# A change to a kernel

A Trainium2 kernel in Tile for eight cores. Each change is traced through the code before it is run; then its result is given, and at the end why.

## The inputs

From the reference program:

~~~python
kernel_name = 'mk_conv_seq_d2_conv_nchw256_17440b'
~~~

The reference program's inputs, by name, type and shape, before any split over the cores:

~~~text
x: bfloat16 [2, 256, 64, 64]
L0_conv_w_qkv: bfloat16 [768, 256]
L0_conv_w_proj: bfloat16 [256, 256]
L1_conv_g_w: bfloat16 [256, 256]
L1_conv_g_b: bfloat16 [256]
L1_conv_theta_w: bfloat16 [64, 64]
L1_conv_theta_b: bfloat16 [64]
L1_conv_phi_w: bfloat16 [64, 192]
L1_conv_phi_b: bfloat16 [64]
L1_conv_W_w: bfloat16 [256, 256]
L1_conv_W_b: bfloat16 [256]
L1_conv_bn_gamma: bfloat16 [256]
L1_conv_bn_beta: bfloat16 [256]
L1_conv_bn_mean: bfloat16 [256]
L1_conv_bn_var: bfloat16 [256]
~~~

## The kernel

This version passes the check below.

~~~python
from contextlib import ExitStack
from concourse import bass, mybir
from concourse.libnrt import PhysicalAddress
from concourse.masks import make_identity
from concourse.replica_groups import get_dma_mask_from_physical, logical_to_physical_core_id
BF = mybir.dt.bfloat16
F32 = mybir.dt.float32
I32 = mybir.dt.int32
ACTF = mybir.ActivationFunctionType
ALU = mybir.AluOpType
AX = mybir.AxisListType
ENG = mybir.EngineType
GROUPS = [list(range(8))]
SCALE = 32.0 ** -0.5
PE_COLS = 1360
SAFE = 40.0
SIDE = [(0, 0, 8), (0, 3, 29), (0, 4, 28), (0, 6, 29), (1, 2, 29), (1, 4, 29), (1, 6, 29)]
SIDE_AT = [g + (9 * k) // 2 for g in (7, 25, 43, 59, 93, 111, 129) for k in range(4)]
SUPERS = [[(0, 1, 2), (3, 4, 5), (6, 7)], [(0, 1), (2, 3), (4, 5), (6, 7)]]
def input_shard_spec():
    return {}
class Kernel:
    def __init__(self, tc, ins, outs):
        self.tc, self.nc, self.ins, self.out = tc, tc.nc, ins, outs[0]
        self.owed = 0
        self.cols = 0
    def open_pools(self, stack):
        tc = self.tc
        self.cp = stack.enter_context(tc.sbuf_pool(name="const", bufs=1))
        self.wp = stack.enter_context(tc.sbuf_pool(name="work", bufs=2))
        self.pp = stack.enter_context(tc.sbuf_pool(name="pexp", bufs=5))
        self.ap = stack.enter_context(tc.psum_pool(name="acc", bufs=1))
        self.rp = stack.enter_context(tc.psum_pool(name="scr", bufs=1))
        self.ps = stack.enter_context(ExitStack())
        self.stack = stack
        self.sp = [self.ps.enter_context(tc.psum_pool(name="s0", bufs=1))]
        self.si = 0
    def scr(self, shape, dt=F32):
        return self.rp.tile(shape, dt, tag="scr", name="scr")
    def tail_pool(self):
        self.ps.close()
        self.tp = self.stack.enter_context(self.tc.psum_pool(name="tail", bufs=1))
    def bank(self, i):
        return lambda shape, dt=F32: self.tp.tile(shape, dt, tag=f"b{i}", name=f"b{i}")
    def acc1(self, shape, dt=F32):
        return self.ap.tile(shape, dt, tag="acc", name="acc1")
    def mm(self, out, lhsT, rhs, **kw):
        n = 1
        for d in rhs.shape[1:]:
            n *= d
        self.cols += n * rhs.shape[0] / 128
        self.nc.tensor.matmul(out, lhsT, rhs, **kw)
    def tr(self, out, in_, ident):
        self.cols += in_.shape[0]
        self.nc.tensor.transpose(out, in_, ident)
    def stile(self):
        self.si += 1
        return self.sp[(self.si - 1) % 2].tile([128, 3, 512], F32, tag="s", name="s")
    def ptile(self):
        return self.pp.tile([128, 3, 512], BF, tag="p", name="p")
    def loads(self):
        nc, cp, ins = self.nc, self.cp, self.ins
        x = ins["x"]
        pid = self.pid = nc.sync.partition_id()
        self.xs = [[cp.tile([128, 2, 1024], BF, name=f"x{b}_{j}") for j in range(4)] for b in range(2)]
        xv = [x[b].rearrange("(hf p) h w -> p hf (h w)", hf=2) for b in range(2)]
        def ldx(b, j, lo, hi, eng):
            eng.dma_start(out=self.xs[b][j][:, :, lo:hi], in_=xv[b][:, :, 1024 * j + lo:1024 * j + hi])
        w3 = cp.tile([96, 256], BF, name="w3")
        self.w3 = w3
        wq = ins["L0_conv_w_qkv"].rearrange("(t h r) c -> t h r c", t=3, h=8)
        ldx(0, 0, 0, 512, nc.scalar)
        nc.sync.dma_start(out=w3[:], in_=wq[:, bass.ds(pid, 1), :, :].rearrange("t h r c -> t (h r) c"))
        ldx(0, 0, 512, 1024, nc.sync)
        for j in range(1, 4):
            ldx(0, j, 0, 1024, nc.sync)
        self.vt = cp.tile([13, 128], BF, name="vt")
        for i, nm in enumerate(["g_b", "W_b", "bn_gamma", "bn_beta", "bn_mean", "bn_var"]):
            nc.sync.dma_start(out=self.vt[2 * i:2 * i + 2, :], in_=ins["L1_conv_" + nm].rearrange("(a p) -> a p", a=2))
        nc.sync.dma_start(out=self.vt[12:13, 0:64], in_=ins["L1_conv_phi_b"].rearrange("(a p) -> a p", a=1))
        nc.sync.dma_start(out=self.vt[12:13, 64:128], in_=ins["L1_conv_theta_b"].rearrange("(a p) -> a p", a=1))
        def nat(nm, parts):
            t = cp.tile([128, 2, 256], BF, name="n_" + nm)
            for a in parts:
                nc.sync.dma_start(out=t[:, a], in_=ins[nm].rearrange("(a p) c -> p a c", a=2)[:, a])
            return t
        whole, halves = (slice(0, 2),), (slice(0, 1), slice(1, 2))
        self.wp_n, self.g_n, self.W_n = nat("L0_conv_w_proj", whole), nat("L1_conv_g_w", halves), nat("L1_conv_W_w", halves)
        self.pt_n = cp.tile([128, 256], BF, name="pt_n")
        nc.gpsimd.memset(self.pt_n[:], 0.0)
        nc.sync.dma_start(out=self.pt_n[0:64, 64:256], in_=ins["L1_conv_phi_w"][:, :])
        nc.sync.dma_start(out=self.pt_n[64:128, 0:64], in_=ins["L1_conv_theta_w"][:, :])
        for j in range(4):
            ldx(1, j, 0, 512, nc.sync)
            ldx(1, j, 512, 1024, nc.sync)
        self.xo = [cp.tile([128, 2, 4, 128], BF, name=f"xo{b}") for b in range(2)]
    def load_own(self):
        nc, x = self.nc, self.ins["x"]
        for b in range(2):
            for hf in range(2):
                src = x[b].rearrange("(hf p) h w -> p hf (h w)", hf=2)[:, hf].rearrange("p (e r t) -> p e r t", e=4, r=8)
                nc.sync.dma_start(out=self.xo[b][:, hf, :, :], in_=src[:, :, bass.ds(self.pid, 1), :].rearrange("p e r t -> p e (r t)"))
    def tiles(self):
        cp, nc = self.cp, self.nc
        self.ident = cp.tile([128, 128], BF, name="ident")
        make_identity(nc, self.ident[:])
        T = lambda shape, name, dt=BF: cp.tile(shape, dt, name=name)
        self.wq4 = T([128, 2, 128], "wq4")
        self.wk4 = T([128, 2, 128], "wk4")
        self.wqk = T([128, 2, 64], "wqk")
        self.wvqk = T([128, 2, 96], "wvqk")
        self.QK = [T([128, 2, 4096], f"qk{b}") for b in range(2)]
        self.Q = [t[:, 0, :] for t in self.QK]
        self.K = [t[:, 1, :] for t in self.QK]
        self.V = [T([128, 32, 33], f"v{b}") for b in range(2)]
        for b in range(2):
            nc.gpsimd.memset(self.V[b][:, :, 32:33], 1.0)
        R4 = lambda f: [[f(b, e) for e in range(4)] for b in range(2)]
        self.att_s = R4(lambda b, e: T([128, 8, 32], f"as{b}{e}"))
        self.att_r = R4(lambda b, e: T([128, 8, 32], f"ar{b}{e}"))
        self.kvr = R4(lambda b, e: T([128, 3, 8, 32], f"kv{b}{e}"))
        self.ph3 = T([128, 8, 32], "ph3")
        self.kp = [T([128, 3, 32], f"kp{i}") for i in range(2)]
        self.ones = T([128, 128], "ones")
        nc.gpsimd.memset(self.ones[:], 1.0)
        for i in range(2):
            nc.gpsimd.memset(self.kp[i][64:128, 2, :], 1.0)
        self.gwa = [[T([128, 257], f"gw{b}{kt}") for kt in range(8)] for b in range(2)]
        for b in range(2):
            for kt in range(8):
                nc.gpsimd.memset(self.gwa[b][kt][:, 256:257], 1.0)
        self.x1 = R4(lambda b, e: T([128, 2, 128], f"x1{b}{e}"))
        self.th = [T([128, 512], f"th{b}") for b in range(2)]
        for b in range(2):
            nc.gpsimd.memset(self.th[b][64:128, :], 0.0)
        self.osb = R4(lambda b, e: T([128, 2, 128], f"osb{b}{e}"))
        self.fin = [T([128, 8, 256], f"fin{e}") for e in range(4)]
        self.ost = [[T([128, 1024], f"ost{q}{h}") for h in range(2)] for q in range(4)]
        self.xt = [T([128, 2, 128], f"xt{q}") for q in range(4)]
        self.yold = [T([128, 257], f"yo{q}") for q in range(4)]
        self.mx = [T([128, 4, 4], f"mx{b}", F32) for b in range(2)]
        self.nrm = T([128, 2, 8], "nrm", F32)
        nc.gpsimd.memset(self.nrm[:], 0.0)
        self.pend = []
        self.attx = T([128, 32, 33], "attx")
        nc.gpsimd.memset(self.attx[:], 0.0)
    def prep_qkv(self):
        nc = self.nc
        warm = self.cp.tile([128, 512], BF, name="warm")
        self.warm = warm
        nc.vector.memset(warm[:], 0.0)
        wps = self.ap.tile([128, 512], F32, tag="acc", name="wps")
        for _ in range(8):
            self.mm(wps[:], warm[:, 0:128], warm[:], start=True, stop=True)
        ps = self.scr([128, 2, 96], BF)
        for hf in range(2):
            self.tr(ps[:, hf, :], self.w3[:, 128 * hf:128 * hf + 128], self.ident[0:96, 0:96])
        self.mm(wps[:], warm[:, 0:128], warm[:], start=True, stop=True)
        for w4, o in ((self.wk4, 32), (self.wq4, 0)):
            nc.vector.tensor_copy(
                out=w4[:].rearrange("p c (r d) -> p c r d", r=4),
                in_=ps[:, :, o:o + 32].unsqueeze(2).to_broadcast([128, 2, 4, 32]))
        nc.vector.tensor_copy(out=self.wvqk[:, :, 0:32], in_=ps[:, :, 64:96])
        nc.vector.tensor_copy(out=self.wvqk[:, :, 32:96], in_=ps[:, :, 0:64])
        nc.vector.tensor_copy(out=self.wqk[:], in_=ps[:, :, 0:64])
    def prep_rest(self):
        nc, cp = self.nc, self.cp
        T = lambda shape, name, dt=BF: cp.tile(shape, dt, name=name)
        vT = T([128, 13], "vT", F32)
        self.vT = vT
        ps = self.scr([128, 16], BF)
        self.tr(ps[:, 0:13], self.vt[:, :], self.ident[0:13, 0:13])
        nc.vector.tensor_copy(out=vT[:], in_=ps[:, 0:13])
        gb = T([128, 2], "gb16")
        nc.vector.tensor_copy(out=gb[:], in_=ps[:, 0:2])
        self.wpT, self.gT, self.WsT = T([128, 2, 256], "wpT"), T([128, 2, 256], "gT"), T([128, 2, 256], "WsT")
        def transposed(dst, src):
            ps = self.scr([128, 2, 256], BF)
            for ch in range(2):
                for oh in range(2):
                    self.tr(ps[:, ch, 128 * oh:128 * oh + 128], src[:, oh, 128 * ch:128 * ch + 128], self.ident[:])
            nc.vector.tensor_copy(out=dst[:], in_=ps[:])
        s = T([128, 2], "s_bn", F32)
        half = T([128, 2], "half", F32)
        nc.gpsimd.memset(half[:], -0.5)
        nc.vector.tensor_scalar(out=s[:], in0=vT[:, 10:12], scalar1=1e-5, scalar2=None, op0=ALU.add)
        nc.gpsimd.tensor_tensor(out=s[:], in0=s[:], in1=half[:], op=ALU.pow)
        for dst, src in ((self.wpT, self.wp_n), (self.gT, self.g_n)):
            yield
            transposed(dst, src)
        yield
        nc.vector.tensor_tensor(out=s[:], in0=s[:], in1=vT[:, 4:6], op=ALU.mult)
        tb = T([128, 2], "tb", F32)
        self.tb = tb
        nc.vector.tensor_tensor(out=tb[:], in0=vT[:, 2:4], in1=vT[:, 8:10], op=ALU.subtract)
        nc.vector.tensor_tensor(out=tb[:], in0=tb[:], in1=s[:], op=ALU.mult)
        nc.vector.tensor_tensor(out=tb[:], in0=tb[:], in1=vT[:, 6:8], op=ALU.add)
        for oh in range(2):
            nc.vector.tensor_scalar(out=self.W_n[:, oh, :], in0=self.W_n[:, oh, :], scalar1=s[:, oh:oh + 1], scalar2=None, op0=ALU.mult)
        transposed(self.WsT, self.W_n)
        yield
        self.ptT = T([128, 2, 128], "ptT")
        ps = self.scr([128, 2, 128], BF)
        for ch in range(2):
            self.tr(ps[:, ch, :], self.pt_n[:, 128 * ch:128 * ch + 128], self.ident[:])
        nc.vector.tensor_copy(out=self.ptT[:], in_=ps[:])
        yield
        ps = self.scr([128, 2])
        for oh in range(2):
            for ch in range(2):
                self.mm(ps[:, oh:oh + 1], self.WsT[:, ch, 128 * oh:128 * oh + 128], gb[:, ch:ch + 1], start=ch == 0, stop=ch == 1)
        nc.vector.tensor_tensor(out=tb[:], in0=tb[:], in1=ps[:, 0:2], op=ALU.add)
        yield
        self.gwT, self.pwT = T([128, 2, 256], "gwT"), T([128, 2, 128], "pwT")
        for dst, w, n in ((self.gwT, self.gT, 256), (self.pwT, self.ptT, 128)):
            ps = self.scr([128, 2, n])
            for ch in range(2):
                for kh in range(2):
                    self.mm(ps[:, ch, :], self.wp_n[:, kh, 128 * ch:128 * ch + 128], w[:, kh, :], start=kh == 0, stop=kh == 1)
            nc.vector.tensor_copy(out=dst[:], in_=ps[:])
            yield
    def xslice(self, b, j, ch, lo, n):
        return self.xs[b][j // 2][:, ch, 512 * (j % 2) + lo:512 * (j % 2) + lo + n]
    def proj(self, ps, b, j, w):
        for ch in range(2):
            self.mm(ps, w[:, ch, :], self.xslice(b, j, ch, 0, 512), start=ch == 0, stop=ch == 1)
    def do_direct(self, kind, b, j):
        w, dst = (self.wq4, self.Q) if kind == "q" else (self.wk4, self.K)
        ps = self.scr([128, 512])
        self.proj(ps[:], b, j, w)
        self.nc.vector.tensor_copy(out=dst[b][:, 512 * j:512 * j + 512], in_=ps[:])
    def do_qk(self, b, j):
        nc = self.nc
        ps = self.scr([64, 512])
        self.proj(ps[:], b, j, self.wqk)
        cols = slice(512 * j, 512 * j + 512)
        for i in range(2):
            nc.vector.tensor_copy(out=self.QK[b][0:32, i, cols], in_=ps[32 * i:32 * i + 32, :])
        for r in range(1, 4):
            nc.sync.dma_start(out=self.QK[b][32 * r:32 * r + 32, :, cols], in_=self.QK[b][0:32, :, cols])
    def do_v(self, b, j):
        nc, wp = self.nc, self.wp
        ps = self.scr([128, 4, 96])
        for kt in range(4):
            for ch in range(2):
                self.mm(ps[:, kt, :], self.xslice(b, j, ch, 128 * kt, 128), self.wvqk[:, ch, :], start=ch == 0, stop=ch == 1)
        nc.vector.tensor_copy(out=self.V[b][:, 4 * j:4 * j + 4, 0:32], in_=ps[:, :, 0:32])
        qk = wp.tile([128, 4, 64], BF, name="nqk")
        nc.vector.tensor_copy(out=qk[:], in_=ps[:, :, 32:96])
        sq = wp.tile([128, 4, 64], F32, name="nsq")
        nc.vector.tensor_tensor(out=sq[:], in0=qk[:], in1=qk[:], op=ALU.mult)
        self.pend.append((b, sq))
        if len(self.pend) > 1:
            self.norm_max(*self.pend.pop(0))
    def norm_max(self, b, sq):
        nc = self.nc
        n = self.wp.tile([128, 8], F32, name="nsum")
        nc.vector.tensor_reduce(out=n[:].rearrange("p (t i) -> p t i", i=2), in_=sq[:].rearrange("p t (i d) -> p t i d", i=2), axis=AX.X, op=ALU.add)
        nc.vector.tensor_tensor(out=self.nrm[:, b, :], in0=self.nrm[:, b, :], in1=n[:], op=ALU.max)
    def side(self, n):
        nc, wp = self.nc, self.wp
        it = SIDE[n // 4]
        if n % 4 == 0:
            b, c, t = it
            ps = self.scr([128, 128])
            self.mm(ps[:], self.K[b][0:32, 128 * t:128 * t + 128], self.Q[b][0:32, 512 * c + 384:512 * c + 512], start=True, stop=True, tile_position=(0, 0))
            self.sx = wp.tile([128, 128], F32, name="sidex")
            nc.vector.tensor_scalar(out=self.sx[:], in0=ps[:], scalar1=SCALE, scalar2=None, op0=ALU.mult)
            self.sides[it] = wp.tile([128, 128], BF, name="sidep")
        q = slice(32 * (n % 4), 32 * (n % 4) + 32)
        nc.gpsimd.tensor_tensor(out=self.sides[it][:, q], in0=self.euler[:], in1=self.sx[:, q], op=ALU.pow)
    def flag(self):
        nc, wp = self.nc, self.wp
        n16 = wp.tile([128, 4], F32, name="n16", bufs=1)
        while self.pend:
            self.norm_max(*self.pend.pop(0))
        nc.vector.tensor_reduce(out=n16[:].rearrange("p (b i) -> p b i", b=2), in_=self.nrm[:].rearrange("p b (t i) -> p b i t", i=2), axis=AX.X, op=ALU.max)
        nb = wp.tile([128, 4], BF, name="nb", bufs=1)
        nc.vector.tensor_scalar(out=nb[:], in0=n16[:], scalar1=1.01, scalar2=None, op0=ALU.mult)
        ps = self.scr([1, 4, 128], BF)
        for i in range(4):
            self.tr(ps[:, i, :], nb[:, i:i + 1], self.ident[:])
        m = wp.tile([1, 4], F32, name="fm", bufs=1)
        nc.vector.tensor_reduce(out=m[:], in_=ps[:], axis=AX.X, op=ALU.max)
        yield
        pr = wp.tile([1, 2], F32, name="fp", bufs=1)
        mv = m[:].rearrange("p (b i) -> p b i", b=2)
        nc.vector.tensor_tensor(out=pr[:], in0=mv[:, :, 0], in1=mv[:, :, 1], op=ALU.mult)
        ok = wp.tile([1, 2], F32, name="fo", bufs=1)
        nc.vector.tensor_scalar(out=ok[:], in0=pr[:], scalar1=(SAFE / SCALE) ** 2, scalar2=None, op0=ALU.is_le)
        bad = wp.tile([1, 1], F32, name="fb", bufs=1)
        nc.vector.tensor_tensor(out=bad[:], in0=ok[:, 0:1], in1=ok[:, 1:2], op=ALU.mult)
        nc.vector.tensor_scalar(out=bad[:], in0=bad[:], scalar1=-1.0, scalar2=1.0, op0=ALU.mult, op1=ALU.add)
        fi = wp.tile([1, 1], I32, name="fi", bufs=1)
        nc.vector.tensor_copy(out=fi[:], in_=bad[:])
        self.fi = fi
        yield
    def fallback(self, pending):
        nc, tc, wp = self.nc, self.tc, self.wp
        fv = nc.values_load(self.fi[0:1, 0:1], engines=mybir.ALL_ENGINES, min_val=0, max_val=1)
        with tc.If(fv > 0, preferred_fallthrough_block=False):
            for b in range(2):
                with tc.For_i(0, 32) as i:
                    q = self.Q[b][0:32, bass.ds(i * 128, 128)]
                    s, t = self.scr([128, 512]), self.acc1([128, 512])
                    p = wp.tile([128, 2, 512], BF, name="fpe", bufs=1)
                    m = wp.tile([128, 2], F32, name="fmx", bufs=1)
                    ya = wp.tile([128, 33], F32, name="fya", bufs=1)
                    nc.vector.memset(m[:], -3.0e38)
                    nc.vector.memset(ya[:], 0.0)
                    with tc.For_i(0, 8) as k:
                        self.mm(s[:], q, self.K[b][0:32, bass.ds(k * 512, 512)], start=True, stop=True)
                        nc.vector.tensor_reduce(out=m[:, 1:2], in_=s[:], axis=AX.X, op=ALU.max)
                        nc.vector.tensor_tensor(out=m[:, 0:1], in0=m[:, 0:1], in1=m[:, 1:2], op=ALU.max)
                    nc.vector.tensor_scalar(out=m[:, 0:1], in0=m[:, 0:1], scalar1=-SCALE, scalar2=None, op0=ALU.mult)
                    with tc.For_i(0, 8) as k:
                        self.mm(s[:], q, self.K[b][0:32, bass.ds(k * 512, 512)], start=True, stop=True)
                        nc.scalar.activation(out=p[:, 0, :], in_=s[:], func=ACTF.Exp, scale=SCALE, bias=m[:, 0:1])
                        tp = t[:, 0:256].bitcast(BF)
                        pt = p[:, 1, :]
                        for a in range(4):
                            self.tr(tp[:, 128 * a:128 * a + 128], p[:, 0, 128 * a:128 * a + 128], self.ident[:])
                        nc.vector.tensor_copy(out=pt, in_=tp)
                        for a in range(4):
                            self.mm(t[:, 256:289], pt[:, 128 * a:128 * a + 128], self.V[b][:, bass.ds(k * 4 + a, 1), :].rearrange("p a d -> p (a d)"), start=a == 0, stop=a == 3)
                        nc.vector.tensor_tensor(out=ya[:], in0=ya[:], in1=t[:, 256:289], op=ALU.add)
                    r = wp.tile([128, 1], F32, name="fr", bufs=1)
                    nc.vector.reciprocal(r[:], ya[:, 32:33])
                    nc.vector.tensor_scalar(out=self.attx[:, bass.ds(i, 1), 0:32].rearrange("p a d -> p (a d)"), in0=ya[:, 0:32], scalar1=r[:], scalar2=None, op0=ALU.mult)
                if b == 0:
                    for e in range(4):
                        nc.vector.tensor_copy(out=self.att_s[0][e][:], in_=self.attx[:, 8 * e:8 * e + 8, 0:32])
            nc.vector.memset(self.attx[:, :, 32:33], 1.0)
            nc.vector.memset(self.Q[1], 0.0)
            nc.vector.memset(self.V[1][:], 0.0)
            for p in pending:
                nc.vector.memset(p[:], 0.0)
    def evac(self, b, cs, acc):
        nc, wp = self.nc, self.wp
        n = len(cs)
        rc = wp.tile([128, 3, 4], F32, name="rc")
        nc.vector.reciprocal(rc[:, 0:n, :], acc[:, 0:n, :, 32])
        if b == 1:
            e = cs[0] // 2
            dst = self.att_s[b][e][:]
            a8 = acc.rearrange("p c k d -> p (c k) d")[:, 0:8, 0:32]
            r8 = rc[:].rearrange("p c k -> p (c k)")[:, 0:8]
            nc.vector.tensor_tensor(out=dst, in0=a8, in1=r8.unsqueeze(2).to_broadcast([128, 8, 32]), op=ALU.mult)
            self.a2a(b, (e,))
            return
        for i, c in enumerate(cs):
            dst = self.att_s[b][c // 2][:, 4 * (c % 2):4 * (c % 2) + 4, :]
            nc.vector.tensor_tensor(out=dst, in0=acc[:, i, :, 0:32], in1=rc[:, i, :].unsqueeze(2).to_broadcast([128, 4, 32]), op=ALU.mult)
    def a2a(self, b, es):
        cc = self.cc
        sem = self.sem_a[b][es[0]]
        inc = 0
        for e in es:
            inc += cc.remote_dma_broadcast_einops(self.att_r[b][e][:], self.att_s[b][e][:], remote_sem=sem, rearrange="R p S f -> S p R f")
        cc.wait_inc(sem, inc, acquire=[self.att_r[b][e][:] for e in es])
    def flip_att(self, b, e, bank=None):
        nc = self.nc
        ps = (bank or self.scr)([128, 2, 128], BF)
        av = self.att_r[b][e][:].rearrange("p h d -> p (h d)")
        for ch in range(2):
            self.tr(ps[:, ch, :], av[:, 128 * ch:128 * ch + 128], self.ident[:])
        aT = self.wp.tile([128, 2, 128], BF, name="aT")
        nc.vector.tensor_copy(out=aT[:], in_=ps[:])
        return aT
    def projected(self, aT, bank=None):
        ps = (bank or self.scr)([128, 2, 128])
        for oh in range(2):
            for ch in range(2):
                self.mm(ps[:, oh, :], self.wpT[:, ch, 128 * oh:128 * oh + 128], aT[:, ch, :], start=ch == 0, stop=ch == 1)
        return ps
    def conv(self, ps, g, pt, src, first, last):
        for oh in (2, 0, 1):
            for ch in range(2):
                w = g[:, ch, 128 * oh:128 * oh + 128] if oh < 2 else pt[:, ch, :]
                self.mm(ps[:, oh, :], w, src[:, ch, :], start=first and oh == 2 and ch == 0, stop=last and oh == 1 and ch == 1, skip_group_check=True)
    def pool(self, kp, ps, ohs):
        nc = self.nc
        for oh in ohs:
            src = ps[:, oh, :].rearrange("p (r w t) -> p w r t", r=2, t=2)
            if oh < 2:
                nc.vector.tensor_reduce(out=kp[:, oh, :], in_=src, axis=AX.XY, op=ALU.max)
            else:
                phf = self.wp.tile([64, 32], F32, name="phf")
                nc.vector.tensor_reduce(out=phf[:], in_=src[0:64], axis=AX.XY, op=ALU.max)
                nc.vector.tensor_scalar(out=kp[0:64, 2, :], in0=phf[:], scalar1=self.vT[0:64, 12:13], scalar2=None, op0=ALU.add)
    def post(self, b, e):
        nc, wp, cc = self.nc, self.wp, self.cc
        aT = self.flip_att(b, e)
        yield
        x1 = self.x1[b][e]
        ps = self.projected(aT)
        nc.vector.tensor_tensor(out=x1[:], in0=ps[:], in1=self.xo[b][:, :, e, :], op=ALU.add)
        if b == 1:
            for oh in range(2):
                nc.gpsimd.tensor_scalar(out=self.xt[e][:, oh, :], in0=x1[:, oh, :], scalar1=self.tb[:, oh:oh + 1], scalar2=None, op0=ALU.add)
        yield
        ps = self.scr([128, 3, 128])
        self.conv(ps, self.gT, self.ptT, x1, True, True)
        kp = self.kp[e % 2]
        self.pool(kp, ps, (2, 0, 1))
        sem = self.sem_k[b][e]
        inc = cc.remote_dma_broadcast_einops(self.kvr[b][e][:], kp[:], remote_sem=sem, repeat="R p a f -> S p a R f")
        if b == 1:
            cc.wait_inc(sem, inc, acquire=[self.kvr[b][e][:]])
        elif e == 3:
            cc.wait_inc(sem, 4 * inc, acquire=[t[:] for t in self.kvr[b]])
        nc.vector.tensor_scalar(out=self.th[b][0:64, 128 * e:128 * e + 128], in0=ps[64:128, 2, :], scalar1=self.vT[64:128, 12:13], scalar2=None, op0=ALU.add)
        yield
    def post_last(self):
        nc, wp, cc = self.nc, self.wp, self.cc
        b, e = 1, 3
        xo = self.xo[b][:, :, e, :]
        pt = {}
        def st(kt):
            s = self.bank((0, 1, 2, 0, 1, 0)[kt])([128, 384])
            self.mm(s[:], self.phi(b, kt, 128), self.th[b][:, 0:384], start=True, stop=True)
            p = pt[kt] = wp.tile([128, 384], BF, name=f"pre{kt}", bufs=1)
            nc.scalar.activation(out=p[:], in_=s[:], func=ACTF.Exp)
        def pav(q, kts):
            for kt in kts:
                self.mm(y[q][:], pt[kt][:, 128 * q:128 * q + 128], self.gwa[b][kt][:], start=kt == 0, stop=kt == 5)
        for kt in range(3):
            st(kt)
        pp = self.scr([128, 128])
        self.mm(pp[:], self.vt[:, :], self.ident[0:13, 12:13].to_broadcast([13, 128]), start=True, stop=False)
        pg = self.acc1([128, 2, 128])
        def conv(g, ptw, src, first):
            for ch in range(2):
                self.mm(pp[:], ptw[:, ch, :], src[:, ch, :], start=False, stop=not first and ch == 1)
            for oh in range(2):
                for ch in range(2):
                    self.mm(pg[:, oh, :], g[:, ch, 128 * oh:128 * oh + 128], src[:, ch, :], start=first and oh + ch == 0, stop=not first and oh + ch == 2, skip_group_check=True)
        conv(self.gT, self.ptT, xo, True)
        st(3)
        st(4)
        y = [self.bank(3 + q)([128, 257]) for q in range(3)]
        pav(0, (0,))
        aT = self.flip_att(b, e, self.bank(2))
        pav(0, (1,))
        st(5)
        conv(self.gwT, self.pwT, aT, False)
        pav(0, (2,))
        kp = self.kp[e % 2]
        sem, kv = self.sem_k[b][e], self.kvr[b][e]
        win = "p (r w t) -> p w r t"
        nc.vector.tensor_reduce(out=kp[0:64, 2, :], in_=pp[0:64, :].rearrange(win, r=2, t=2), axis=AX.XY, op=ALU.max)
        nc.scalar.copy(out=self.th[b][0:64, 128 * e:128 * e + 128], in_=pp[64:128, :])
        inc = cc.remote_dma_broadcast_einops(self.ph3[:], kp[:, 2, :], remote_sem=sem, repeat="R p f -> S p R f")
        cc.wait_inc(sem, inc, acquire=[self.ph3[:]])
        for oh in range(2):
            nc.vector.tensor_reduce(out=kp[:, oh, :], in_=pg[:, oh, :].rearrange(win, r=2, t=2), axis=AX.XY, op=ALU.max)
        inc = cc.remote_dma_broadcast_einops(kv[:, 0:2], kp[:, 0:2, :], remote_sem=self.sem_g, repeat="R p a f -> S p a R f")
        cc.wait_inc(self.sem_g, inc, acquire=[kv[:, 0:2]])
        pav(0, range(3, 6))
        self.pav, self.ypre, self.aT3 = pav, y, aT
    def residual_last(self, part):
        if part == 0:
            self.rs3 = self.acc1([128, 2, 128])
            self.mm(self.rs3[:], self.ident[:], self.xo[1][:, :, 3, :], start=True, stop=False, skip_group_check=True)
            return
        for oh in range(2):
            for ch in range(2):
                self.mm(self.rs3[:, oh, :], self.wpT[:, ch, 128 * oh:128 * oh + 128], self.aT3[:, ch, :], start=False, stop=oh + ch == 2, skip_group_check=True)
    def phi(self, b, kt, rows):
        return self.kvr[b][kt // 2][0:rows, 2].rearrange("p r k -> p (r k)")[:, 128 * (kt % 2):128 * (kt % 2) + 128]
    def gw(self, b, e, bank=None):
        ps = (bank or self.scr)([128, 2, 256])
        for k in range(2):
            for ch in range(2):
                self.mm(ps[:, k, :], self.kvr[b][e][:, ch].rearrange("p r k -> p (r k)")[:, 128 * k:128 * k + 128], self.WsT[:, ch, :], start=ch == 0, stop=ch == 1)
        return ps
    def l1max(self, b, e, qs, ps):
        nc = self.nc
        for i, q in enumerate(qs):
            self.mm(ps[:, i, :], self.th[b][:, 128 * q:128 * q + 128], self.kvr[b][e][:, 2].rearrange("p r k -> p (r k)"), start=True, stop=True)
        nc.vector.tensor_reduce(out=self.mx[b][:, qs[0]:qs[0] + len(qs), e], in_=ps[:, 0:len(qs), :], axis=AX.X, op=ALU.max)
    def maxes(self, b, e):
        ps = self.gw(b, e)
        for k in range(2):
            self.nc.vector.tensor_copy(out=self.gwa[b][2 * e + k][:, 0:256], in_=ps[:, k, :])
        yield
        todo = [(k, (e,)) for k in range(e)] + [(e, (0, 1)), (e, (2, 3))]
        todo = [(k, tuple(q for q in qs if q <= e)) for k, qs in todo]
        for k, qs in todo:
            if qs:
                self.l1max(b, k, qs, self.scr([128, 2, 256]))
                yield
    def negmax(self, b):
        nc, wp = self.nc, self.wp
        m = wp.tile([128, 4], F32, name="m1")
        nc.vector.tensor_reduce(out=m[:], in_=self.mx[b][:], axis=AX.X, op=ALU.max)
        nm = wp.tile([128, 4], BF, name="nm1")
        nc.vector.tensor_scalar(out=nm[:], in0=m[:], scalar1=-1.0, scalar2=None, op0=ALU.mult)
        yield
        ps = self.scr([128, 512])
        for q in range(4):
            self.mm(ps[64:65, 128 * q:128 * q + 128], nm[:, q:q + 1], self.ident[:], start=True, stop=True)
        nc.vector.tensor_copy(out=self.th[b][64:65, :], in_=ps[64:65, :])
    def send_out(self, b, q):
        cc, sem, nc = self.cc, self.sem_o[b], self.nc
        fin = self.fin[q]
        inc = cc.remote_dma_broadcast_einops(fin[:], self.osb[b][q][:].rearrange("p h t -> p (h t)"), remote_sem=sem, repeat="R p f -> S p R f")
        if q == 3:
            cc.wait_inc(sem, 4 * inc, acquire=[t[:] for t in self.fin])
    def store(self, b, q):
        nc = self.nc
        o = self.xs[b][q]
        fv = self.fin[q][:].rearrange("p r (h t) -> p r h t", h=2)
        ov = self.out[b].rearrange("(oh p) h w -> p oh (h w)", oh=2)
        for oh in range(2):
            nc.vector.tensor_copy(out=o[:, oh, :].rearrange("p (r t) -> p r t", r=8), in_=fv[:, :, oh, :])
            nc.sync.dma_start(out=ov[:, oh, 1024 * q:1024 * q + 1024], in_=o[:, oh, :])
    def l1_s(self, b, s, kts):
        for i, kt in enumerate(kts):
            self.mm(s[:, i, :], self.phi(b, kt, 128), self.th[b][:, :], start=True, stop=True)
    def yav(self, b, y, pt, q, kts):
        for kt in kts:
            self.mm(y, pt[kt][:, 128 * q:128 * q + 128], self.gwa[b][kt][:], start=kt == 0, stop=kt == 7)
    def ynorm(self, y, act):
        nc, wp = self.nc, self.wp
        r = wp.tile([128, 1], F32, name="r1")
        nc.vector.reciprocal(r[:], y[:, 256:257])
        yn = wp.tile([128, 256], BF, name="yn")
        if act:
            nc.scalar.activation(out=yn[:], in_=y[:, 0:256], func=ACTF.Copy, scale=r[:])
        else:
            nc.vector.tensor_scalar(out=yn[:], in0=y[:, 0:256], scalar1=r[:], scalar2=None, op0=ALU.mult)
        return yn
    def yout(self, b, q, yn, yt):
        nc = self.nc
        for oh in range(2):
            self.tr(yt[:, oh, :], yn[:, 128 * oh:128 * oh + 128], self.ident[:])
        for oh in range(2):
            nc.vector.scalar_tensor_tensor(out=self.osb[b][q][:, oh, :], in0=yt[:, oh, :], scalar=self.tb[:, oh:oh + 1], in1=self.x1[b][q][:, oh, :], op0=ALU.add, op1=ALU.add)
        self.send_out(b, q)
    def l1(self, b):
        nc = self.nc
        yield from self.negmax(b)
        yield
        pt = []
        for lo, n in ((0, 3), (3, 3), (6, 2)):
            s, p = self.stile(), self.ptile()
            self.l1_s(b, s, range(lo, lo + n))
            nc.scalar.activation(out=p[:, 0:n, :], in_=s[:, 0:n, :], func=ACTF.Exp)
            self.goal += PE_COLS * n / 3
            pt += [p[:, i, :] for i in range(n)]
            yield
        for q in range(4):
            y = self.scr([128, 257])
            self.yav(b, y[:], pt, q, range(4))
            yield
            self.yav(b, y[:], pt, q, range(4, 8))
            yn = self.ynorm(y, False)
            yield
            self.yout(b, q, yn, self.scr([128, 2, 128], BF))
            yield
        for q in range(4):
            self.store(b, q)
            yield
    def l1_pre(self, b):
        nc, wp = self.nc, self.wp
        m = wp.tile([128, 3], F32, name="m1")
        nc.vector.tensor_reduce(out=m[:], in_=self.mx[b][:, 0:3, 0:3], axis=AX.X, op=ALU.max)
        nm = wp.tile([128, 3], BF, name="nm1")
        nc.vector.tensor_scalar(out=nm[:], in0=m[:], scalar1=-1.0, scalar2=None, op0=ALU.mult)
        yield
        ps = self.scr([128, 512])
        for q in range(3):
            self.mm(ps[64:65, 128 * q:128 * q + 128], nm[:, q:q + 1], self.ident[:], start=True, stop=True)
        nc.vector.tensor_copy(out=self.th[b][64:65, 0:384], in_=ps[64:65, 0:384])
        yield
    def l1_tail(self, b):
        nc, wp = self.nc, self.wp
        th, bank = self.th[b], self.bank
        one = lambda n, shape, dt: [wp.tile(shape, dt, name=f"{n}{q}", bufs=1) for q in range(4)]
        nm, al, junk = one("nmt", [128, 1], F32), one("alt", [128, 1], F32), one("jk", [128, 512], BF)
        dg = one("dg", [128, 128], BF)
        pn, pT = one("pn", [128, 256], BF), one("pT", [128, 256], BF)
        rr, yn = one("rr", [128, 1], F32), one("ynt", [128, 256], BF)
        n3 = wp.tile([128, 2], F32, name="n3", bufs=1)
        p3, p3t = self.ptile(), self.ptile()
        p3f = p3[:].rearrange("p a f -> p (a f)")
        p3tf = p3t[:].rearrange("p a f -> p (a f)")
        P = {}
        def scores(dst, q, src):
            self.mm(dst, th[:, 128 * q:128 * q + 128], src.rearrange("p r k -> p (r k)"), start=True, stop=True)
        def negmax(dst, src, init, q):
            nc.vector.tensor_scalar(out=junk[q][:, 0:src.shape[1]], in0=src, scalar1=-1.0, scalar2=init, op0=ALU.mult, op1=ALU.min, accum_out=dst)
        s3 = [self.acc1([128, 512]), self.scr([128, 256])]
        for e in (2, 0, 1):
            scores(s3[e // 2][:, 256 * (e % 2):256 * (e % 2) + 256], 3, self.kvr[b][e][:, 2])
        def red3(i):
            negmax(n3[:, i:i + 1], s3[i][:], None if i else n3[:, 1:2], 3)
        def exp3(i):
            src, lo, n = [(s3[0][:], 0, 512), (s3[1][:], 512, 256), (P["s", 3], 768, 256)][i]
            nc.scalar.activation(out=p3f[:, lo:lo + n], in_=src, func=ACTF.Exp, bias=nm[3][:])
        def T3(i, bk):
            lo, n = 4 * i, 4
            t = P["t3", i] = bank(bk)([128, 128 * n], BF)
            for k in range(n):
                self.tr(t[:, 128 * k:128 * k + 128], p3f[:, 128 * (lo + k):128 * (lo + k) + 128], self.ident[:])
        def G3(i):
            nc.vector.tensor_copy(out=p3tf[:, 512 * i:512 * i + 512], in_=P["t3", i][:])
        def V3(ks, bk):
            if ks[0] == 0:
                P["y", 3] = bank(bk)([128, 257])
            y = P["y", 3]
            for k in ks:
                self.mm(y[:], p3tf[:, 128 * k:128 * k + 128], self.gwa[b][k][:], start=k == 0, stop=k == 7)
        def yold(q):
            nc.scalar.copy(out=self.yold[q][:], in_=self.ypre[q][:])
        def S(qs, bk):
            t = bank(bk)([128, len(qs), 256])
            for k, q in enumerate(qs):
                P["s", q] = t[:, k, :]
                scores(t[:, k, :], q, self.ph3[:])
        def R(q):
            negmax(nm[q][:], P["s", q], 0.0 if q < 3 else n3[:, 0:1], q)
        def E(q):
            nc.scalar.activation(out=pn[q][:], in_=P["s", q], func=ACTF.Exp, bias=nm[q][:])
        def A(q):
            nc.scalar.activation(out=al[q][:], in_=nm[q][:], func=ACTF.Exp)
        def F(q, bk):
            P["t", q] = bank(bk)([128, 256], BF)
            for k in range(2):
                self.tr(P["t", q][:, 128 * k:128 * k + 128], pn[q][:, 128 * k:128 * k + 128], self.ident[:])
        def G(q):
            nc.vector.tensor_copy(out=pT[q][:], in_=P["t", q][:])
        def D(q):
            nc.vector.tensor_scalar(out=dg[q][:], in0=self.ident[:], scalar1=al[q][:], scalar2=None, op0=ALU.mult)
        def V(q, bk):
            y = P["y", q] = bank(bk)([128, 257])
            self.mm(y[:], dg[q][:], self.yold[q][:], start=True, stop=False)
            for k in range(2):
                self.mm(y[:], pT[q][:, 128 * k:128 * k + 128], self.gwa[b][6 + k][:], start=False, stop=k == 1)
        def C(q):
            nc.vector.reciprocal(rr[q][:], P["y", q][:, 256:257])
        def N(q):
            nc.scalar.activation(out=yn[q][:], in_=P["y", q][:, 0:256], func=ACTF.Copy, scale=rr[q][:])
        def O(q, bk):
            yt = P["o", q] = bank(bk)([128, 2, 128], BF)
            for oh in range(2):
                self.tr(yt[:, oh, :], yn[q][:, 128 * oh:128 * oh + 128], self.ident[:])
        def W(q):
            nc.vector.tensor_tensor(out=self.osb[b][q][:], in0=P["o", q][:], in1=self.xt[q][:], op=ALU.add)
        def gwc(k):
            nc.scalar.copy(out=self.gwa[b][6 + k][:, 0:256], in_=P["g"][:, k, :])
        yold(0)
        red3(1)
        S((0,), 0)
        S((1,), 2)
        S((2, 3), 3)
        R(0)
        E(0)
        A(0)
        P["g"] = self.gw(b, 3, bank(1))
        R(1)
        gwc(0)
        gwc(1)
        E(1)
        A(1)
        R(2)
        F(0, 0)
        D(0)
        G(0)
        red3(0)
        self.pav(1, range(4))
        V(0, 1)
        C(0)
        E(2)
        N(0)
        F(1, 2)
        self.pav(1, (4, 5))
        yold(1)
        A(2)
        G(1)
        D(1)
        F(2, 0)
        R(3)
        self.pav(2, (0, 1))
        O(0, 1)
        G(2)
        W(0)
        V(1, 4)
        D(2)
        C(1)
        exp3(0)
        exp3(1)
        nc.vector.tensor_scalar(out=yn[1][:], in0=P["y", 1][:, 0:256], scalar1=rr[1][:], scalar2=None, op0=ALU.mult)
        self.pav(2, (2, 3, 4, 5))
        yold(2)
        exp3(2)
        T3(0, 0)
        self.residual_last(0)
        G3(0)
        O(1, 2)
        W(1)
        V(2, 5)
        self.residual_last(1)
        C(2)
        N(2)
        for oh in range(2):
            nc.scalar.activation(out=self.xt[3][:, oh, :], in_=self.rs3[:, oh, :], func=ACTF.Identity, bias=self.tb[:, oh:oh + 1])
        T3(1, 2)
        V3((0, 1, 2, 3), 4)
        G3(1)
        O(2, 1)
        W(2)
        V3((4, 5, 6, 7), 4)
        C(3)
        N(3)
        O(3, 0)
        W(3)
        self.gather(b)
    def gather(self, b):
        tc, cc, nc = self.tc, self.cc, self.nc
        for arm in tc.SwitchCoreId([ENG.Pool], n=128):
            rank = arm.logical % 8
            base = arm.logical - rank
            phys = lambda r: logical_to_physical_core_id(base + r, 0)
            root = PhysicalAddress.from_phys(phys(0))
            for q in range(4):
                for h in range(2):
                    mine = self.ost[q][h][:, 128 * rank:128 * rank + 128]
                    if rank == 0:
                        nc.gpsimd.tensor_copy(out=mine, in_=self.osb[b][q][:, h, :])
                        continue
                    cc.remote_dma(
                        mine, self.osb[b][q][:, h, :], remote_sem=self.sem_o[b][2 * q + h],
                        pid=root.pnc, routing_id=root.rid, dma_engine_mask=get_dma_mask_from_physical(phys(rank), phys(0)))
            if rank == 0:
                inc = sum(get_dma_mask_from_physical(phys(r), phys(0)).bit_count() for r in range(1, 8))
                for q in range(4):
                    for h in range(2):
                        cc.wait_inc(self.sem_o[b][2 * q + h], inc, acquire=[self.ost[q][h][:]])
        ov = self.out[b].rearrange("(oh p) h w -> p oh (h w)", oh=2)
        with tc.If(self.pid == 0):
            for q in range(4):
                for h in range(2):
                    nc.sync.dma_start(out=ov[:, h, 1024 * q:1024 * q + 1024], in_=self.ost[q][h][:])
    def order(self):
        items = []
        for b in range(2):
            for cs in SUPERS[b]:
                for j in range(8):
                    if b == 0 and cs[0] == 0 and j == 0:
                        items += [(b, cs, c, kt) for c in cs for kt in range(4)]
                    else:
                        items += [(b, cs, c, 4 * j + kt) for kt in range(4) for c in cs]
        return items
    def run(self):
        nc, tc = self.nc, self.tc
        self.prep_qkv()
        items = self.order()
        groups = [items[i:i + 3] for i in range(0, len(items), 3)]
        done = set()
        def need(kind, b, j):
            if (kind, b, j) in done:
                return False
            if kind == "v":
                self.do_v(b, j)
                done.add((kind, b, j))
            elif b == 0 and j < 3:
                self.do_direct(kind, b, j)
                done.add((kind, b, j))
            else:
                self.do_qk(b, j)
                done.update({("q", b, j), ("k", b, j)})
            return True
        def early(ps, w, lo, n):
            for ch in range(2):
                self.mm(ps, w[:, ch, :], self.xslice(0, lo // 512, ch, lo % 512, n), start=ch == 0, stop=ch == 1)
        with tc.psum_pool(name="head", bufs=1) as hp:
            ka, qa = self.acc1([128, 384]), self.scr([128, 256])
            qb, q1, kb = [hp.tile([128, n], F32, tag=f"h{n}", name=f"h{n}") for n in (256, 512, 128)]
            early(ka[:], self.wk4, 0, 384)
            early(qa[:], self.wq4, 0, 256)
            early(qb[:], self.wq4, 256, 256)
            early(q1[:], self.wq4, 512, 512)
            early(kb[:], self.wk4, 384, 128)
            nc.scalar.copy(out=self.K[0][:, 0:384], in_=ka[:])
            nc.vector.tensor_copy(out=self.Q[0][:, 0:256], in_=qa[:])
            nc.scalar.copy(out=self.Q[0][:, 256:512], in_=qb[:])
            nc.vector.tensor_copy(out=self.Q[0][:, 512:1024], in_=q1[:])
            nc.vector.tensor_copy(out=self.K[0][:, 384:512], in_=kb[:])
        self.sp.append(self.ps.enter_context(tc.psum_pool(name="s1", bufs=1)))
        done.update({("q", 0, 0), ("k", 0, 0), ("q", 0, 1)})
        def first():
            for u in "q2 v0 k1 v1 k2 k3 v2 k4 v3 k5 v4 k6 v5 k7 v6 v7".split():
                if need(u[0], 0, int(u[1])):
                    yield
        def second():
            self.load_own()
            yield from self.prep_rest()
            for j in range(8):
                for kind in "kv":
                    if need(kind, 1, j):
                        yield
            yield from self.flag()
        def third():
            while self.g < 90:
                yield
            for e in range(4):
                yield from self.post(0, e)
                yield
            for e in range(4):
                yield from self.maxes(0, e)
            yield from self.l1(0)
        def fourth(e):
            yield from self.post(1, e)
            yield
            yield from self.maxes(1, e)
        self.g = 0
        self.sides = {}
        self.euler = self.cp.tile([128, 32], F32, name="euler")
        nc.gpsimd.memset(self.euler[:], 2.718281828459045)
        A, B = first(), second()
        C = third()
        D = [fourth(e) for e in range(3)] + [self.l1_pre(1)]
        ready = {}
        pq = []
        accs = {}
        def av(p, off, its):
            for i, (b, cs, c, t) in enumerate(its):
                need("v", b, t // 4)
                new = (b, cs) not in accs
                if new:
                    accs[b, cs] = [self.ap.tile([128, 512], F32, tag="acc", name="acc"), 0]
                bank, cnt = accs[b, cs]
                acc = bank[:, 0:396].rearrange("p (c k d) -> p c k d", c=3, k=4)
                accs[b, cs][1] = cnt + 1
                if new and b == 1:
                    for ci, c2 in enumerate(cs):
                        for k in range(4):
                            self.mm(acc[:, ci, k, :], self.ident[:], self.attx[:, 4 * c2 + k, :], start=ci + k == 0, stop=False, skip_group_check=True)
                    new = False
                last = cnt + 1 == 32 * len(cs)
                if last:
                    for sb, sc, t2 in SIDE:
                        if sb == b and sc in cs:
                            self.mm(
                                acc[:, cs.index(sc), 3, :], self.sides[sb, sc, t2][:], self.V[b][:, t2, :],
                                start=False, stop=False, skip_group_check=True)
                for k in range(3 if (b, c, t) in SIDE else 4):
                    self.mm(
                        acc[:, cs.index(c), k, :], p[:, off + i, 128 * k:128 * k + 128], self.V[b][:, t, :],
                        start=new and k == 0, stop=last and k == 3, skip_group_check=True)
                if last:
                    self.evac(b, cs, acc)
                    for c2 in cs:
                        if c2 % 2:
                            ready[b, c2 // 2] = self.g
                    if b == 0 and cs == SUPERS[0][-1]:
                        for _ in B:
                            pass
                        self.fallback([e[0] for e in pq])
                        self.a2a(0, range(4))
        def fill():
            live = accs.get(pq[0][2][0][:2])
            if not live:
                self.owed = min(self.goal - self.cols, 896)
            while live and self.cols < self.goal:
                self.mm(live[0][:, 396:508], self.warm[:, 0:128], self.warm[:, 0:112], start=False, stop=False, skip_group_check=True)
        for g, its in enumerate(groups):
            self.g = g
            its.sort(key=lambda it: (it[0], it[1], (it[0], it[2], it[3]) in SIDE))
            short = 128 * ((its[-1][0], its[-1][2], its[-1][3]) in SIDE)
            assert not any((b, c, t) in SIDE for b, cs, c, t in its[:-1])
            self.cols, self.goal = 0, PE_COLS
            for (b, cs, c, t) in its:
                need("q", b, c)
                need("k", b, t // 4)
            s = self.stile()
            while self.owed > 0:
                self.mm(s[:, 0, 0:224], self.warm[:, 0:128], self.warm[:, 0:224], start=True, stop=True)
                self.owed -= 224
            for i, (b, cs, c, t) in enumerate(its):
                r = 32 * ((3 * g + i) % 4)
                n = 512 - short * (i == len(its) - 1)
                self.mm(s[:, i, 0:n], self.K[b][r:r + 32, 128 * t:128 * t + 128], self.Q[b][r:r + 32, 512 * c:512 * c + n], start=True, stop=True, tile_position=(r, 0))
            p = self.ptile()
            n = 512 * len(its) - short
            flat = "p a f -> p (a f)"
            nc.scalar.activation(out=p[:].rearrange(flat)[:, 0:n], in_=s[:].rearrange(flat)[:, 0:n], func=ACTF.Exp, scale=SCALE)
            pq.append((p, 0, its))
            while len(pq) > 2:
                p0, off, its0 = pq.pop(0)
                n0 = sum(it[:2] == its0[0][:2] for it in its0)
                av(p0, off, its0[:n0])
                if n0 < len(its0):
                    pq.insert(0, (p0, off + n0, its0[n0:]))
                    break
            gens = [A, B] if g < 6 or g % 2 == 0 else [B, A]
            gens.append(C)
            gens += [D[e] for e in range(4) if (1, min(e, 2)) in ready and g >= ready[1, min(e, 2)] + 3]
            if g in SIDE_AT[::4]:
                gens = []
            for gen in gens if g < 5 or g % 2 == 0 or g >= 88 else []:
                if next(gen, "end") != "end":
                    break
            for n, at in enumerate(SIDE_AT):
                if at == g:
                    b, c, t = SIDE[n // 4]
                    need("q", b, c)
                    need("k", b, t // 4)
                    self.side(n)
            if g > 3:
                fill()
        while pq:
            self.cols, self.goal = 0, PE_COLS
            av(*pq.pop(0))
            if pq:
                fill()
        self.g = 10 ** 6
        for gen in [C] + D:
            for _ in gen:
                pass
        self.tail_pool()
        self.post_last()
        self.l1_tail(1)
def kernel(tc, ins, outs):
    k = Kernel(tc, ins, outs)
    with ExitStack() as stack:
        k.open_pools(stack)
        k.tiles()
        recv = [t[:] for bt in k.att_r for t in bt] + [t[:] for bt in k.kvr for t in bt] + [t[:] for t in k.fin] + [t[:] for q in k.ost for t in q] + [k.ph3[:]]
        with tc.collective(replica_groups=GROUPS, shared_outs=recv, sems=20) as cc:
            k.cc = cc
            sems = list(cc.sems)
            take = lambda n: [sems.pop() for _ in range(n)]
            k.sem_a = [take(1) * 4, take(4)]
            k.sem_k = [take(1) * 4, take(4)]
            k.sem_o = [take(1)[0], take(8)]
            k.sem_g = take(1)[0]
            k.loads()
            with tc.manual_schedule(engines={ENG.PE, ENG.Activation, ENG.DVE, ENG.SP, ENG.Pool}):
                k.run()
~~~

## The check

Each version is built for the chip and then run in the instruction-level simulator with its race detector on. The run must end, and the outputs must be finite and agree with the reference within bounds. A version can fail by a data race, a semaphore race, a deadlock, NaN or inf, wrong values, a read of memory that it has not written, or a refusal by the build. The simulator fills memory that was never written with NaN and refuses most reads of bytes that still belong to an earlier tile. Tile gives a tile its slot at its first write; tiles of one tag take their slots in the order in which the code first writes them, while other ready work may be reordered; a deadlock over slots is found when the kernel is built.

## Change 1, to the kernel above

~~~diff
--- before.py
+++ after.py
@@ -14,8 +14,8 @@
 SCALE = 32.0 ** -0.5
 PE_COLS = 1360
 SAFE = 40.0
-SIDE = [(0, 0, 8), (0, 3, 29), (0, 4, 28), (0, 6, 29), (1, 2, 29), (1, 4, 29), (1, 6, 29)]
-SIDE_AT = [g + (9 * k) // 2 for g in (7, 25, 43, 59, 93, 111, 129) for k in range(4)]
+SIDE = [(0, 0, 11), (0, 3, 29), (0, 4, 28), (0, 6, 29), (1, 2, 29), (1, 4, 29), (1, 6, 29), (1, 7, 25)]
+SIDE_AT = [g + (9 * k) // 2 for g in (9, 25, 43, 59, 89, 107, 123, 141) for k in range(4)]
 SUPERS = [[(0, 1, 2), (3, 4, 5), (6, 7)], [(0, 1), (2, 3), (4, 5), (6, 7)]]
 def input_shard_spec():
     return {}
@@ -266,7 +266,7 @@
             self.mm(ps[:], self.K[b][0:32, 128 * t:128 * t + 128], self.Q[b][0:32, 512 * c + 384:512 * c + 512], start=True, stop=True, tile_position=(0, 0))
             self.sx = wp.tile([128, 128], F32, name="sidex")
             nc.vector.tensor_scalar(out=self.sx[:], in0=ps[:], scalar1=SCALE, scalar2=None, op0=ALU.mult)
-            self.sides[it] = wp.tile([128, 128], BF, name="sidep")
+            self.sides[it] = wp.tile([128, 128], BF, name="sidep", bufs=3)
         q = slice(32 * (n % 4), 32 * (n % 4) + 32)
         nc.gpsimd.tensor_tensor(out=self.sides[it][:, q], in0=self.euler[:], in1=self.sx[:, q], op=ALU.pow)
     def flag(self):
@@ -550,6 +550,7 @@
             self.goal += PE_COLS * n / 3
             pt += [p[:, i, :] for i in range(n)]
             yield
+        yield
         for q in range(4):
             y = self.scr([128, 257])
             self.yav(b, y[:], pt, q, range(4))
@@ -863,7 +864,7 @@
         def fill():
             live = accs.get(pq[0][2][0][:2])
             if not live:
-                self.owed = min(self.goal - self.cols, 896)
+                self.owed = min(self.goal - self.cols, 1120)
             while live and self.cols < self.goal:
                 self.mm(live[0][:, 396:508], self.warm[:, 0:128], self.warm[:, 0:112], start=False, stop=False, skip_group_check=True)
         for g, its in enumerate(groups):
~~~

### Trace

1. Hunks in order.
   - `SIDE`: first entry moves from t=8 to t=11; `(1, 7, 25)` is added.
   - `SIDE_AT`: bases become 9, 25, 43, 59, 89, 107, 123, 141.
   - Tag `sidep` gets three slots (+256 bytes per partition).
   - `l1` gets one bare `yield` after its three exps.
   - The cap on `owed` rises from 896 to 1120, feeding warm matmuls into `s[:, 0, 0:224]`.

2. Does each SIDE item end its group, as `assert not any(... for ... in its[:-1])` demands? For `(0,0,11)`, j=2 and kt=3 give item 24+9=33, so group 11 = items 33..35, all in super (0,1,2). The sort key puts the SIDE item third. `(1,7,25)` is item 448+48+2+1=499, in group 166 (498..500), all cs (6,7); it also sorts last. `(1,2,29)` is item 378, group 126; `(1,4,29)` is 442, group 147; `(1,6,29)` is 506, group 168. No group holds two, so the assertion holds.

3. Are the columns left unwritten ever read? In group 11, item 2 gets n=384, and the exp covers `0:n` with n=1536-128=1408. `p[:, 2, 384:512]` stays unwritten. `for k in range(3 if (b, c, t) in SIDE else 4)` skips exactly that block. Group 166 behaves alike. The missing term enters through `self.sides[...]` and `V[b][:, t2, :]` at `cs.index(7)=1`, slot k=3. Neither super's last item has t=11 or t=25, so the `stop` at k=3 remains.

4. Are the side inputs and quarters ready? Offsets are 0, 4, 9, 13. Side 0 runs at 9, 13, 18, 22; its super ends with group 31, consumed at g=33. Its K columns 1408:1536 come from `need("k", 0, 2)`, already needed by group 8. Side 4 runs at 89, 93, 98, 102. Item 255 lies in group 85, whose first part is consumed at g=87; there `for _ in B: pass` finishes every batch-1 projection and `fallback` is traced. Thus g=89 follows the possible `memset(self.Q[1])`. Side 5 ends at 120, before use near 151. Side 6 ends at 136 and side 7 at 154, while the final av comes after g=170. No two entries of `SIDE_AT` coincide, and each tile's four quarters finish before the next `self.sx` is made.

5. Could three `sidep` slots lock? Side 3 (59) takes side 0's slot, last read at 33. Side 4 (89) follows side 1 (65); side 5 (107) follows side 2 (65); side 6 (123) follows side 3 (87); side 7 (141) follows side 4, read when item 383 of group 127 is consumed at g=129. Every previous reader comes earlier in the code, so no cyclic wait forms.

6. Does the extra `yield` hold `ptile` slots dangerously? C has 32 yields before `l1`. Starting at 90 and skipping 107, step 32 falls at g=122; 123 is skipped. `negmax` takes 124 and 125, the exps 126, 127, 128, the new yield 129, and the first `yav` 130. The old base 129 emptied `gens` there, so the old `yav` also began at 130. With three l1 tiles held, two of five slots serve the main loop: exp(g) waits for av(g-2), which PE issues after S(g) and which needs only exp(g-2). No circular dependence appears.

7. C now ends one group later than before, about g=146. D's three `fourth` generators start later, and whatever remains is drained by `for gen in [C] + D` before `post_last`. Their order is unchanged, so the writers of `th`, `gwa` and `kvr` still precede the tail.

8. The warm matmuls: 1120/224 = 5 writes, all full-array, each with `start=True`, inside bank 0 of the new `s` tile. The following S matmul restarts that bank with `start=True` and n of at least 384, covering columns 0:224. All run on PE; the Trainium skill's TensorE page states that matmuls start and complete in program order.

9. Space: const tiles sum to about 165.8 KB, `pexp` is 5*3072=15360 bytes, and work is about 26.2 KB including the new 256. That gives about 207,300 of about 212,800 bytes before small padding (`gwa` 16*30, `yold` 4*30, small tiles). About 1,500 bytes of padding leave room.

10. Pool order with collectives: the pow calls may sit behind waits on peers, but those peer sends depend only on earlier items of the same program. Side 7's pow at 154 precedes the last batch-1 send in trace order, so no cross-core cycle follows.

11. No fault was found. The riskiest new access is the read of `sides[1,7,25]` at the final av; quarters written at 141..154 on Pool close it. The forecast is a pass.

Verdict before the run: it passes the check (chance of passing: 90 in 100).

### Result

The version passed the check.

## Why change 1 passed

A near version deadlocked:

~~~text
concourse.bass_interp.DeadlockException: Deadlock detected!
Tile sidep_4287 (needed by I-4288, InstTensorTensor from kernel.py::271) is waiting for a slot of tag 'sidep' (without tag= or offset=, a tile's tag is its name) of pool 'work' (bufs=2); all of that tag's slots are held by sidep_3401, sidep_3806.
If the tiles on a line above must be live at the same time, raise bufs= for their tag or give some of them another tag.
Core 0, ins I-4317, InstRemoteDMABroadcastHostgenTriggerAnt from kernel.py::507 deadlocked waiting for instruction I-4288, InstTensorTensor from kernel.py::271 to start in instruction I-4317
[cut]
~~~

From that version to this one:

~~~diff
--- before.py
+++ after.py
@@ -267,5 +267,5 @@
             self.sx = wp.tile([128, 128], F32, name="sidex")
             nc.vector.tensor_scalar(out=self.sx[:], in0=ps[:], scalar1=SCALE, scalar2=None, op0=ALU.mult)
-            self.sides[it] = wp.tile([128, 128], BF, name="sidep")
+            self.sides[it] = wp.tile([128, 128], BF, name="sidep", bufs=3)
         q = slice(32 * (n % 4), 32 * (n % 4) + 32)
         nc.gpsimd.tensor_tensor(out=self.sides[it][:, q], in0=self.euler[:], in1=self.sx[:, q], op=ALU.pow)
~~~

The fragile place is the eighth side tile. Its first `pow` is issued on Pool at g=141, one group before `send_out(0, 3)`.

With three slots, side 7 follows side 4. Side 4's reader runs at g=129, when group 127 (item 383) is consumed, so `name="sidep", bufs=3` finds a free slot.

With two slots, side 7 follows side 5, whose reader is the last `av` of super (4,5): item 447, group 149, consumed at g=151. The message fits. `sidep_4287` waits while `sidep_3401` and `sidep_3806`, likely sides 5 and 6, hold both slots. I-4317 is the broadcast in `send_out`, stuck behind I-4288.

The ring likely closes through `store`. Its DVE copies of `fin` wait for the count declared in `send_out`, since `wait_inc` itself holds no engine. Later DVE evacuations of `scr` then stall, and PE never reaches g=151. The message is cut, so that part is inferred.

The deciding rule comes from the message: a tile's first write waits for a slot of its tag. The code adds that Pool keeps its written order under `manual_schedule`.

On a chip. No chip run of this version is shown, and a pass in the simulator leaves that open.

The trace in hindsight. Step 5 decided it: its slot predecessors and readers (33, 65, 87, 129) recount correctly. It did not ask what two slots would do.

Step 6 is false at "needs only exp(g-2)": the `av` at g=129 also reads side 4 through `self.sides[sb, sc, t2]`. Its quarters were issued by g=102, so the conclusion stands.

Step 9's "work is about 26.2 KB" recounts to 25,568 bytes unpadded, for about 206,680 in all. The pass settles the space doubt.

Step 10 considered `pow` behind peers' sends; the near failure is a send behind `pow`. Its closing line about 154 misses the pair 141 and 142.

To carry over. When side tiles are added or moved on an in-order engine, list for each new tile the last reader of the slot it inherits. Check that this reader precedes the tile's first write in the code, and which sends are queued behind that write.
